# A change to a kernel

A Trainium2 kernel in raw Bass. Each change is traced through the code before it is run; then its result is given, and at the end why.

## The inputs

From the reference program:

~~~python
kernel_name = 'mk_flamingo_gated_d1_seqx_r4_0c01fd'
~~~

The reference program's inputs, by name, type and shape:

~~~text
x: float32 [16, 128, 256]
ctx_1024: float32 [16, 128, 256]
g_xattn: float32 [1]
g_ffn: float32 [1]
L0_xattn_igate_w: float32 [8, 768]
L0_xattn_igate_b: float32 [8]
L0_xattn_fgate_w: float32 [8, 768]
L0_xattn_fgate_b: float32 [8]
L0_xattn_norm_w: float32 [256]
L0_ffn_rw1: float32 [256, 1024]
L0_ffn_rb1: float32 [1024]
L0_ffn_rw2: float32 [1024, 8]
L0_ffn_rb2: float32 [8]
L0_ffn_ew1: float32 [8, 256, 1024]
L0_ffn_eb1: float32 [8, 1024]
L0_ffn_ew2: float32 [8, 1024, 256]
L0_ffn_eb2: float32 [8, 256]
~~~

## The kernel

This version passes the check below. Parts that the changes do not touch are left out, as marked.

~~~python
from contextlib import ExitStack
import numpy as np
import concourse.bass as bass
from concourse import mybir
ALU = mybir.AluOpType
ACT = mybir.ActivationFunctionType
AXX = mybir.AxisListType.X
F32 = mybir.dt.float32
F32R = mybir.dt.float32r
BF16 = mybir.dt.bfloat16
I32 = mybir.dt.int32
U32 = mybir.dt.uint32
P = 128
NB, S, C = 16, 128, 256
NH, DH = 8, 32
N = NB * S
H = 1024
NE, TOPK, CAP = 8, 2, 1024
KC = C // P
KH = H // P
PAIRS = NB // 2
TILES = (N * TOPK + NE * (P - 1)) // P
SLOTS = NE * CAP
EMPTY_ROW = SLOTS
# ... lines 25 to 31 stand in the diff
DEN_MAX = 1.0e18
GW = 32
NG = P // GW
class Count:
    def __init__(self, sem):
        self.sem, self.n = sem, 0
    def inc(self, ins):
        ins.then_inc(self.sem, 1)
        self.n += 1
# ... lines 41 to 51 left out
def has(p):
    return 0 <= p < PAIRS
def reached(eng, sem, value):
    if isinstance(value, int) and value <= 0:
        return
# ... lines 57 to 63 stand in the diff
    def dram(name, shape, dt):
        return nc.dram_tensor(name, shape, dt, kind="Internal").ap()
    m_dram = dram("m_dram", (NB, NH * S), F32)
    xf_tab = dram("xf_tab", (N + P, C), F32)
    meta_tab = dram("meta_tab", (SLOTS + P, 2), I32)
    with ExitStack() as stack:
        def sb(name, shape, dt=F32):
            return stack.enter_context(nc.sbuf_tensor(name, shape, dt))
        def sem(name):
            return stack.enter_context(nc.semaphore(name))
        ps = stack.enter_context(nc.psum_tensor("ps", [P, 8, 512], F32))
        cst_sb = sb("cst_sb", [P, 464])
# ... lines 76 to 84 stand in the diff
        far_i = sb("far_i", [P, P], BF16)
        tok_sb = sb("tok_sb", [P, NB], I32)
# ... lines 87 to 89 left out
        norm_sb = sb("norm_sb", [P, C])
        normg = sb("normg", [P, C])
        g2 = sb("g2", [P, 2])
        tg = sb("tg", [P, 2])
# ... lines 94 to 100 stand in the diff
        def part_at(name, shape, at, dt=F32):
            return nc.alloc_sbuf_tensor_at(name, shape, dt, offset=arena_at + at)
        W_BYTES = 4 * WS * KC * H
        LAST = 4 * (WS - 1) * KC * H
        w1h = part_at("w1h", [P, WS, KC, H], 0, F32R)
        w1l = part_at("w1l", [P, WS, KC, H], W_BYTES, F32R)
        w2h = part_at("w2h", [P, WS, KH, C], 2 * W_BYTES, F32R)
# ... lines 108 to 154 left out
        mask = sb("mask", [P, 2, NE], BF16)
        before = sb("before", [P, 2, NE], BF16)
        pm = sb("pm", [P, 2, 2, NE])
        pos = sb("pos", [P, 2, 2])
        over = sb("over", [P, 2, 2])
        slot = sb("slot", [P, 2, 2])
# ... lines 161 to 189 stand in the diff
        xTh = sb("xTh", [P, KC, P], F32R)
        xTl = sb("xTl", [P, KC, P], F32R)
        hTh = sb("hTh", [P, KH, P], F32R)
        hTl = sb("hTl", [P, KH, P], F32R)
        S4 = ps[:, 0:4, 0:256]
        O2 = ps[:, 4, 0:NH * (DH + 1)].rearrange("p (g n) -> p g n", g=2)
        O4 = O2.rearrange("p g (j d) -> p g j d", j=4)
        LGT = ps[:, 7, 0:2 * P]
# ... lines 198 to 203 stand in the diff
        M0 = (ps[:, 5:7, :], ps[:, bass.ds(4, 2, 3), :])
        GTS = ps[:, 6, 0:NB * 16].rearrange("p (b n) -> p b n", b=NB)
        FC = ps[:, 2, 2 * P:3 * P]
# ... lines 207 to 219 left out
        HP = ps[:, 0:2, :]
        HT = ps[:, 2:4, :].rearrange("p b (m t) -> p (b m) t", m=4)
        YP = ps[:, 4, 0:C]
        XT = ps[:, 5, 0:KC * P].rearrange("p (c t) -> p c t", c=KC)
# ... lines 224 to 228 left out
        raw_in = [sem(f"raw_in{part}") for part in range(2)]
        b2_in = sem("b2_in")
        rw1h_ready = sem("rw1h_ready")
        rw1l_ready = sem("rw1l_ready")
        w1h_ready = sem("w1h_ready")
        w1l_ready = sem("w1l_ready")
        w2h_ready = sem("w2h_ready")
        w2l_ready = sem("w2l_ready")
# ... lines 237 to 280 left out
        rows_out = sem("rows_out")
# ... lines 282 to 292 left out
        pfx_done = sem("pfx_done")
# ... lines 294 to 300 stand in the diff
        var_r, rstd_r = sem("var_r"), sem("rstd_r")
        dve_step = sem("dve_step")
        act_step = sem("act_step")
        metag_in = [sem(f"metag_in{u}") for u in range(UB)]
        metas_in = [sem(f"metas_in{u}") for u in range(UB)]
        gathered = [sem(f"gathered{u}") for u in range(UB)]
# ... lines 307 to 321 left out
        def consts(eng):
            eng.wait_ge(cst_in, 16 * N_CST)
# ... lines 324 to 340 stand in the diff
            return w[:, bass.ds(place, 1), :, :].rearrange("p a k n -> p (a k n)")
# ... lines 342 to 350 left out
        def _(sp):
# ... lines 352 to 363 left out
            sp.dma_start(tri[:], tri_in).then_inc(tri_in_s, 16)
            sp.dma_start(norm_sb[:], norm_w.partition_broadcast(P)).then_inc(norm_in, 16)
            sp.dma_start(g2[:, 0:1], g_x.partition_broadcast(P)).then_inc(norm_in, 16)
            sp.dma_start(g2[:, 1:2], g_f.partition_broadcast(P)).then_inc(norm_in, 16)
# ... lines 368 to 374 stand in the diff
            sp.dma_start(meta_tab, meta_init).then_inc(tables_init, 16)
            sp.wait_ge(setup_pool, 2)
            sp.dma_start(xf_tab[N:N + P, :], zeros[:]).then_inc(tables_init, 16)
            sp.dma_start(out[N:N + P, :], zeros[:]).then_inc(tables_init, 16)
# ... lines 379 to 386 left out
            def body(j):
                p = j - 2
                if j and has(j + 1):
                    sp.wait_ge(d_ready, 2 * j + 1)
                    load_m(j + 1, 0)
                if has(p):
                    sp.wait_ge(xf_ready, p + 1)
                    sp.dma_start(out[p * 2 * P:(p + 1) * 2 * P, :].rearrange("(b p) c -> p b c", p=P),
                                 xr[:]).then_inc(rows_out, 16)
                    sp.dma_start(xf_tab[p * 2 * P:(p + 1) * 2 * P, :].rearrange("(b p) c -> p b c", p=P),
                                 xf[:, p % 2, :, :]).then_inc(rows_out, 16)
# ... lines 398 to 414 stand in the diff
                return row, lambda: sp.dma_start(dst[:, u, :], meta_tab[bass.ds(row, P), :]).then_inc(s, 16)
            def for_gather(i, u, j):
                _, load = load_meta(i, u, meta_g, metag_in[u])
                reached(sp, gathered[u], 16 * j)
                load()
            def for_scatter(i, u, j):
                _, load = load_meta(i, u, meta_s, metas_in[u])
# ... lines 422 to 458 stand in the diff
            sp.wait_ge(rows_out, 32 * PAIRS)
        @block.tensor
        def _(pe):
            def transposes_T(g, *chunks):
                for c in chunks:
# ... lines 464 to 469 left out
                    for u in range(GB):
                        src = xn[:, g % 2, u, :] if c < 2 else pairs[:, 2 * g + u // 2, 2 + u % 2, :]
                        ins = pe.transpose(ps[:, c, u * P:(u + 1) * P], src[:, c % 2 * P:(c % 2 + 1) * P], ident[:])
# ... lines 473 to 526 left out
            def router_hidden(p, m):
# ... lines 528 to 534 left out
                for n, (w, t, k) in enumerate(terms):
                    ins = pe.matmul(RH(m), w[:, k, m * P:(m + 1) * P], t[:, k, :],
                                    start=(n == 0), stop=(n == len(terms) - 1))
                ins.then_inc(rh_done, 1)
            def router_logits(p):
                pe.wait_ge(rh_ready, KH * (p + 1))
                reached(pe, pfx_read, p)
                for half_of in range(2):
                    for n in range(NG):
                        m = NG * half_of + n
                        ins = pe.matmul(LGT[GW * n:GW * (n + 1), :], rw2_sb[:, m, :], hbuf[:, m, :],
                                        start=(half_of == 0), stop=(half_of == 1), tile_position=(0, GW * n))
                ins.then_inc(lgT_done, 1)
            def logits_back(p):
                pe.wait_ge(lgT_ready, p + 1)
                for b in range(2):
                    ins = pe.matmul(LG[:, b, :], lgT[:, b, :], fold[:, 0:NE], start=True, stop=True)
# ... lines 552 to 557 stand in the diff
                ins.then_inc(pfx_done, 1)
            def body(j):
# ... lines 560 to 639 left out
            pe.wait_ge(d_ready, 1)
# ... lines 641 to 652 stand in the diff
                for c in range(KC):
                    ins = pe.transpose(XT[:, c, :], xg[:, u, c * P:(c + 1) * P], ident[:])
# ... lines 655 to 661 stand in the diff
                    for q, (t, w, k) in enumerate(terms):
                        ins = pe.matmul(HP[:, n, :], t[:, k, :],
                                        w[:, bass.ds(place_of(code), 1), k, n * 512:(n + 1) * 512].rearrange("p a n -> p (a n)"),
                                        start=(q == 0), stop=(q == len(terms) - 1))
                ins.then_inc(l1_done, 1)
            def h_transpose(i):
                pe.wait_ge(h_act, i + 1)
                reached(pe, hpre_ready, 2 * i)
                for m in range(KH):
# ... lines 671 to 677 stand in the diff
                        pe.wait_ge(hTl_ready, 2 * i + m // 4 + 1)
                    for t, w in ((hTh, w2h), (hTh, w2l), (hTl, w2h)):
                        first, last = m == 0 and (t, w) == (hTh, w2h), m == KH - 1 and t is hTl
                        ins = pe.matmul(YP, t[:, m, :],
# ... lines 682 to 706 stand in the diff
            chain = Count(dve_step)
            def link(ins):
                chain.inc(ins)
                chain.wait(ve)
# ... lines 711 to 768 left out
            def rest_of_xfT(p):
                ve.wait_ge(xfT_ready, p + 1)
                ve.tensor_tensor(xfTl, ps[:, 5:7, 256:512],
                                 xfTh.bitcast(F32), ALU.subtract).then_inc(xfTl_ready, 1)
            def rest_of_rw1():
                late_consts(ve)
# ... lines 775 to 780 stand in the diff
                                 split_weights(w1h, place).bitcast(F32), ALU.subtract).then_inc(w1l_ready, 1)
            def rest_of_w2(e, place):
                ve.wait_ge(w2h_ready, e + 1)
                ve.tensor_tensor(split_weights(w2l, place), raw_weights(e % 2, 1),
                                 split_weights(w2h, place).bitcast(F32), ALU.subtract).then_inc(w2l_ready, 1)
# ... lines 786 to 830 left out
            def mark(p):
# ... lines 832 to 835 left out
                ve.tensor_tensor(before[:, 1, :], before[:, 0, :], mask[:, 0, :], ALU.add).then_inc(mask_ready, 1)
            def shares(p):
                ve.wait_ge(ee_ready, p + 1)
                link(ve.tensor_scalar(s1[:], ee[:], 1.0, None, ALU.add))
                link(ve.reciprocal(pr[:, :, 0:1], s1[:]))
                link(ve.tensor_tensor(pr[:, :, 1:2], ee[:], pr[:, :, 0:1], ALU.mult))
                ve.wait_ge(pfx_done, p + 1)
                ve.tensor_tensor(pm[:], oh[:], PFX.unsqueeze(2).broadcast_to([P, 2, 2, NE]),
                                 ALU.mult).then_inc(pfx_read, 1)
            def place(p):
                ve.wait_ge(pfx_read, p + 1)
                link(ve.tensor_reduce(pos[:], pm[:], AXX, ALU.add))
                link(ve.tensor_scalar(over[:], pos[:], float(CAP), float(4 * SLOTS), ALU.is_ge, ALU.mult))
# ... lines 849 to 856 left out
            def body(j):
# ... lines 858 to 867 left out
                if has(j - 1):
                    square_sums(j - 1)
                    denominators(j - 1)
# ... lines 871 to 876 stand in the diff
                    rest_of_xfT(j - 2)
# ... lines 878 to 887 left out
                if has(j - 1):
# ... lines 889 to 897 stand in the diff
            consts(ve)
            for c in range(2):
                link(ve.tensor_copy(w_gc[:, c, 0:16], w_gate[:, c, :]))
            ve.tensor_tensor(w_gc[:, 2:4, 0:16], w_gate[:, 2:4, :], w_gate[:, 4:6, :], ALU.add).then_inc(setup_dve, 1)
# ... lines 902 to 909 left out
            ve.tensor_scalar(far_i[:], ident, FAR, None, ALU.mult).then_inc(far_ready, 1)
            copy_gates(2)
            copy_gates(3)
            chain.restart(ve)
            gate_curves()
# ... lines 915 to 950 stand in the diff
                                 xTh[:].rearrange("p k t -> p (k t)").bitcast(F32), ALU.subtract).then_inc(xTl_ready, 1)
            def bias_h(i, e):
                for q in range(2):
                    if q == 0:
                        ve.wait_ge(ht_done, i + 1)
                    ms = slice(4 * q, 4 * q + 4)
                    ve.tensor_tensor(hpre[:, ms, :], HT[:, ms, :],
                                     b1[:, bass.ds(e, 1), ms].rearrange("p a m -> p (a m)").unsqueeze(2)
                                     .broadcast_to([P, 4, P]), ALU.add).then_inc(hpre_ready, 1)
            def rest_of_h(i):
                for q in range(2):
                    ve.wait_ge(hT_ready, 2 * i + q + 1)
                    ms = slice(4 * q, 4 * q + 4)
                    ve.scalar_tensor_tensor(hTl[:, ms, :], hpre[:, ms, :], 0.0, hTh[:, ms, :].bitcast(F32),
                                            ALU.max, ALU.subtract).then_inc(hTl_ready, 1)
            def bias_y(i, e):
                ve.wait_ge(l2_done, i + 1)
# ... lines 968 to 1000 stand in the diff
                for c in chunks:
                    act.wait_ge(t_done, copied(g, c))
                    act.activation(qk_chunk(g, c), ps[:, c, :].rearrange("p (a u t) -> p a u t", a=2, u=2),
                                   ACT.Copy).then_inc(qkT_ready, 1)
            def copy_v(p):
                act.wait_ge(vc_done, p + 1)
                for u in range(2):
                    ins = act.activation(v_of(2 * p + u)[:, :, 0:DH],
# ... lines 1009 to 1047 left out
            def split_rw1():
                late_consts(act)
                act.activation(rw1h.rearrange("p k h -> p (k h)"), hbuf[:].rearrange("p m t -> p (m t)"),
                               ACT.Copy).then_inc(rw1h_ready, 1)
            def split_off(part, e, place):
# ... lines 1053 to 1058 stand in the diff
            def body(j):
                def relus(p, *chunks):
# ... lines 1061 to 1068 left out
                relus(j - 3, 4, 5)
                if has(j - 1):
# ... lines 1071 to 1078 stand in the diff
                    decay(j, 1)
                relus(j - 2, 0)
                if has(j - 3):
                    gate_exp(j - 3)
                relus(j - 2, 1)
                if has(j):
# ... lines 1085 to 1094 stand in the diff
            copy_v(0)
            copy_T(2, 2, 3)
# ... lines 1097 to 1117 left out
            act.wait_ge(setup_pool, SETUP)
# ... lines 1119 to 1126 stand in the diff
                act.activation(xTh[:].rearrange("p k t -> p (k t)"), ps[:, 5, 0:KC * P], ACT.Copy).then_inc(xT_ready, 1)
            def copy_h(i):
                act.wait_ge(l1_done, i + 1)
                reached(act, ht_done, i)
                act.activation(h_sb, HP.rearrange("p b n -> p (b n)"), ACT.Copy).then_inc(h_act, 1)
            def relu_h(i):
                for q in range(2):
                    act.wait_ge(hpre_ready, 2 * i + q + 1)
                    if q == 0:
                        reached(act, l2_done, i)
                    ms = slice(4 * q, 4 * q + 4)
                    act.activation(hTh[:, ms, :], hpre[:, ms, :], ACT.Relu).then_inc(hT_ready, 1)
            def gate_y(i, u, j):
                act.wait_ge(yb_ready, i + 1)
# ... lines 1141 to 1166 stand in the diff
            pool.memset(zeros[:], 0.0).then_inc(setup_pool, 1)
            pool.memset(w_gc[:], 0.0).then_inc(setup_pool, 1)
            pool.memset(rw2_sb[:], 0.0).then_inc(setup_pool, 1)
            pool.memset(rb2_sb[:], 0.0).then_inc(setup_pool, 1)
# ... lines 1171 to 1175 left out
            def causal(p, u):
                pool_waits(pool, step, (m_bc_in[u], 16 * p))
                pool.affine_select(out=m_bc[:, u, :].rearrange("p (h s) -> p h s", h=NH),
                                   in_=m_bc[:, u, :].rearrange("p (h s) -> p h s", h=NH),
                                   pattern=[[0, NH], [1, S]], compare_op=ALU.is_ge, fill=FAR,
                                   base=0, channel_multiplier=-1).then_inc(masked, 1)
# ... lines 1182 to 1187 left out
            def body(j):
                if j and has(j):
                    causal(j, 1)
                if has(j - 1):
                    power(rs[:], vh[:], 16, var_h, rstd_h, j)
                if has(j + 1):
                    causal(j + 1, 0)
                if has(j - 4):
                    send_slots(j - 4)
                if has(j - 1):
                    power(rstd[:, 0, 0:2], vare[:, 0, 0:2], 2, var_r, rstd_r, j)
# ... lines 1199 to 1203 left out
                    pool.memset(v_part[g][:, :, :, DH], 1.0).then_inc(setup_pool, 1)
# ... lines 1205 to 1215 stand in the diff
                                        bass.IndirectOffsetOnAxis(meta_g[:, u, 0:1].bitcast(U32), 0),
                                        bounds_check=N + P - 1, oob_is_err=True).then_inc(gathered[u], 16)
# ... lines 1218 to 1223 left out
            def tile_body(j, first, left):
                for u in range(UB):
                    i = UB * j + u
                    if left is None or u + AHEAD < left:
                        gather(i + AHEAD, (u + AHEAD) % UB, j + (u + AHEAD) // UB)
# ... lines 1229 to 1235 stand in the diff
            with pool.Fori(1, TILES // UB - 2) as j:
                tile_body(j, False, None)
            tile_body(TILES // UB - 2, False, 2 * UB)
# ... lines 1239 to 1243 left out
def kernel(**inputs):
# ... lines 1245 to 1256 left out
    cst = _np.zeros((P, 464), _np.float32)
    cst[:, 0:P] = _np.eye(P)
    cst[:, P:2 * P] = -_np.triu(_np.ones((P, P)))
    cst[:, 256:264] = _np.arange(NE)
# ... lines 1261 to 1267 stand in the diff
    tri = _np.ones((P, 2, P), _np.float32)
    tri[:, 0, :] = _np.triu(_np.ones((P, P)), 1)
    a["tri"] = tri.astype(ml_dtypes.bfloat16)
# ... lines 1271 to 1284 left out
~~~

## The check

Each version is built for the chip and then run in the instruction-level simulator with its race detector on. The run must end, and the outputs must be finite and agree with the reference within bounds. A version can fail by a data race, a semaphore race, a deadlock, NaN or inf, wrong values, a read of memory that it has not written, or a refusal by the build. The simulator fills memory that was never written with NaN and refuses most reads of bytes that still belong to an earlier tile.

## Change 1, to the kernel above

~~~diff
--- before.py
+++ after.py
@@ -25,7 +25,11 @@
 UB = 3
 WS = 3
 AHEAD = 4
+NX = NE + 1
+EP = 6
+EARLY = EP * 2 * P * TOPK // NE // P
 assert TILES % UB == 0 and NB % 4 == 0 and PAIRS == NE
+assert EARLY == UB and (N * TOPK - EARLY * P + NE * (P - 1)) // P <= TILES - EARLY
 EPS_LN, EPS_DEN = 1e-5, 1e-6
 SCALE = float(DH) ** -0.5
 FAR = 1.0e30
@@ -57,7 +61,6 @@
     eng.wait_ge(sem, value)
 LAG = 4
 BODIES = PAIRS + LAG
-IDLE_MM = 56
 GB = 4
 def build(nc, x, ctx_in, g_x, g_f, wg, gb, norm_w, rw1, rb1t, rw2, rb2, ew1, eb1t, ew2, eb2,
           cst, tri_in, tokids, meta_init, out):
@@ -76,9 +79,11 @@
         ident = cst_sb[:, 0:P]
         triu_neg = cst_sb[:, P:2 * P]
         iota_e = cst_sb[:, 256:256 + NE]
-        blk_thr = cst_sb[0:1, 264:272]
-        exp_row = cst_sb[0:1, 272:280]
-        tile_id = cst_sb[0:1, 280:280 + TILES]
+        blk_thr = cst_sb[:, 264:272]
+        exp_row = cst_sb[:, 272:280]
+        tile_of = cst_sb[:, 280:281]
+        row_of_tile = cst_sb[:, 281:282]
+        follows = cst_sb[:, 282:282 + NX]
         fold = cst_sb[:, 320:336]
         cmat = cst_sb[:, 336:464]
         tri = sb("tri", [P, 2, P], BF16)
@@ -94,7 +99,7 @@
         rb1_sb = sb("rb1_sb", [P, KH])
         rw2_sb = sb("rw2_sb", [P, KH, GW])
         rb2_sb = sb("rb2_sb", [P, 1])
-        b1 = sb("b1", [P, NE, KH])
+        b1 = sb("b1", [P, NX, KH])
         pairs = sb("pairs", [P, PAIRS, 8, C])
         arena_at = (nc.sbuf_base + 31) // 32 * 32
         sb("arena", [P, 4 * WS * KC * H])
@@ -161,29 +166,31 @@
         slot_i = sb("slot_i", [P, 2, 4], I32)
         meta = sb("meta", [P, 2, 4, 2], I32)
         gT = d_sb[:].rearrange("p a n -> p (a n)").rearrange("p (g n) -> p g n", g=NB // GB)
-        cnt = sb("cnt", [1, NE])
-        blk = sb("blk", [1, NE, 8])
-        nblk = sb("nblk", [1, NE])
-        ones_r = sb("ones_r", [1, NE])
-        end = sb("end", [1, NE])
-        start = sb("start", [1, NE])
-        base = sb("base", [1, NE])
-        plan = part_at("plan", [P, 4, 512], LAST)
-        ge, gs, inr, rowc = (plan[0:1, q, 0:TILES * NE].rearrange("p (t e) -> p t e", e=NE) for q in range(4))
-        eidx = sb("eidx", [1, TILES])
-        rsum = sb("rsum", [1, TILES])
-        emp = sb("emp", [1, TILES])
-        sched_row = sb("sched_row", [1, TILES], I32)
-        sched_e = sb("sched_e", [1, TILES], I32)
-        sched_code = sb("sched_code", [1, TILES], I32)
-        after1 = sb("after1", [1, TILES])
-        after2 = sb("after2", [1, TILES])
+        top_n = sb("top_n", [P, NE])
+        top_v = sb("top_v", [P, NE])
+        top_i = sb("top_i", [P, NE], U32)
+        top_f = sb("top_f", [P, 1])
+        done_rows = sb("done_rows", [P, NE])
+        first_row = sb("first_row", [P, NX])
+        cnt = sb("cnt", [P, NX])
+        blk = sb("blk", [P, NX, 8])
+        nblk = sb("nblk", [P, NX])
+        ones_r = sb("ones_r", [P, NX])
+        end = sb("end", [P, NX])
+        start = sb("start", [P, NX])
+        base = sb("base", [P, NX])
+        ge, inr, rowc, aft = (sb(f"plan{q}", [P, NX]) for q in range(4))
+        rsum = sb("rsum", [P, 1])
+        asum = sb("asum", [P, 1])
+        plan = sb("plan", [P, 3])
+        sched = sb("sched", [1, 3, TILES], I32)
+        sched_row, sched_code, sched_pos = (sched[:, q, :] for q in range(3))
         meta_g = sb("meta_g", [P, UB, 2], I32)
         meta_s = sb("meta_s", [P, UB, 2], I32)
         w_raw = pairs[:, 0:4, :, :].rearrange("p (s l) m c -> p s l (m c)", s=2)
         work = pairs[:, 4:8, :, :].rearrange("p a m c -> p (a m c)")
-        b2 = work[:, 0:NE * C].rearrange("p (e c) -> p e c", e=NE)
-        xg, y = (work[:, q:q + UB * C].rearrange("p (u c) -> p u c", u=UB) for q in (NE * C, NE * C + UB * C))
+        b2 = work[:, 0:NX * C].rearrange("p (e c) -> p e c", e=NX)
+        xg, y = (work[:, q:q + UB * C].rearrange("p (u c) -> p u c", u=UB) for q in (NX * C, NX * C + UB * C))
         h_sb = work[:, 4096:5120]
         hpre = work[:, 5120:6144].rearrange("p (m t) -> p m t", m=KH)
         yb = work[:, 6144:6144 + C]
@@ -198,6 +205,7 @@
         LG = ps[:, 7, 256:256 + 2 * NE].rearrange("p (b e) -> p b e", b=2)
         PFX = ps[:, 7, 384:384 + 2 * NE].rearrange("p (b e) -> p b e", b=2)
         CNT = ps[:, 7, 448:448 + NE]
+        PLAN = ps[0:1, 7, 0:3 * P].rearrange("p (q t) -> p q t", q=3)
         T4 = ps[:, 5:7, 256:512].rearrange("p k (b t) -> p k b t", b=2)
         def VC(p):
             return ps[:, 6 if p in (5, 7) else 7, :].rearrange("p (b n) -> p b n", b=2)
@@ -294,7 +302,9 @@
         pfx_read = sem("pfx_read")
         slots_ready = sem("slots_ready")
         slots_sent = [sem(f"slots_sent{q}") for q in range(2)]
-        cnt_done = sem("cnt_done")
+        top_ready = sem("top_ready")
+        plan_ready = sem("plan_ready")
+        plan_done = sem("plan_done")
         sched_ready = sem("sched_ready")
         var_x, rstd_x = sem("var_x"), sem("rstd_x")
         var_h, rstd_h = sem("var_h"), sem("rstd_h")
@@ -324,17 +334,17 @@
         def late_consts(eng):
             eng.wait_ge(late_in, 16 * N_LATE)
         def tile_code(eng, i):
-            return eng.value_load(sched_code[0:1, bass.ds(i, 1)], min_val=0, max_val=3 * NE - 1)
+            return eng.value_load(sched_code[0:1, bass.ds(i, 1)], min_val=0, max_val=3 * NX - 1)
         def place_of(code):
-            return code % NE % WS
-        def load_weights(eng, e, place, parts=(0, 1)):
+            return code % NX % WS
+        def load_weights(eng, pos, expert, place, parts=(0, 1)):
             for part in parts:
-                if not (isinstance(e, int) and e == 0):
-                    eng.wait_ge(raw_in[part], 16 * e)
+                if not (isinstance(pos, int) and pos == 0):
+                    eng.wait_ge(raw_in[part], 16 * pos)
                 src, n = ((ew1, KC), (ew2, KH))[part]
                 rows = w_raw[:, bass.ds(place, 1), part, :].rearrange("p a n -> p (a n)")
                 eng.dma_start(rows.rearrange("p (k n) -> p k n", k=n),
-                              src[bass.ds(e, 1), :, :].rearrange("a (k p) n -> p (a k) n", p=P)).then_inc(raw_in[part], 16)
+                              src[bass.ds(expert, 1), :, :].rearrange("a (k p) n -> p (a k) n", p=P)).then_inc(raw_in[part], 16)
         def raw_weights(place, part):
             return w_raw[:, bass.ds(place, 1), part, :].rearrange("p a n -> p (a n)")
         def split_weights(w, place):
@@ -368,7 +378,7 @@
             sp.wait_ge(setup_pool, 4)
             for dst, src in ((tok_sb[:], tokids), (rb1_sb[:], rb1t),
                              (rw2_sb[:, :, 0:NE], rw2.rearrange("(m p) e -> p m e", p=P)),
-                             (rb2_sb[0:NE, :], rb2.unsqueeze(1)), (b1[:], eb1t),
+                             (rb2_sb[0:NE, :], rb2.unsqueeze(1)), (b1[:, 1:NX, :], eb1t),
                              (hbuf[:].rearrange("p m t -> p (m t)").rearrange("p (k h) -> p k h", k=KC),
                               rw1.rearrange("(k p) h -> p k h", p=P))):
                 sp.dma_start(dst, src).then_inc(late_in, 16)
@@ -398,17 +408,28 @@
                 if j and has(j + 1):
                     sp.wait_ge(d_ready, 2 * j + 2)
                     load_m(j + 1, 1)
-                if p in (1, PAIRS - 2):
-                    load_weights(sp, int(p > 1), int(p > 1))
-            for j in range(PAIRS + 2):
+            for j in range(PAIRS + 1):
                 body(j)
-            sp.dma_start(b2.rearrange("p e c -> p (e c)"),
+            sp.wait_ge(top_ready, 1)
+            top = sp.value_load(top_i[0:1, 0:1].bitcast(I32), min_val=0, max_val=NE - 1)
+            load_weights(sp, 0, top, 0)
+            sp.dma_start(b1[:, 0:1, :], eb1t[:, bass.ds(top, 1), :]).then_inc(b2_in, 16)
+            body(PAIRS + 1)
+            sp.dma_start(b2[:, 0, :], eb2[bass.ds(top, 1), :].rearrange("a c -> (a c)").partition_broadcast(P)).then_inc(b2_in, 16)
+            sp.dma_start(b2[:, 1:NX, :].rearrange("p e c -> p (e c)"),
                          eb2.rearrange("e c -> (e c)").partition_broadcast(P)).then_inc(b2_in, 16)
+            load_weights(sp, 1, 0, 1)
+            for q in range(2):
+                sp.wait_ge(slots_sent[q], 16 * 4 * EP // 2)
+            top_rows = meta_tab[0:SLOTS, :].rearrange("(e c) a -> e c a", c=CAP)[bass.ds(top, 1), :, :]
+            for dst, s in ((meta_g, metag_in), (meta_s, metas_in)):
+                for i in range(EARLY):
+                    sp.dma_start(dst[:, i, :], top_rows[:, i * P:(i + 1) * P, :].rearrange("e c a -> (e c) a")).then_inc(s[i], 16)
+            sp.wait_ge(gathered[0], 16)
             sp.wait_ge(w1l_ready, 1)
-            load_weights(sp, 2, 0, (0,))
+            load_weights(sp, 2, 1, 0, (0,))
             for q in range(2):
                 sp.wait_ge(slots_sent[q], 16 * 4 * PAIRS // 2)
-            sp.dma_start(meta_g[:, 0, :], meta_tab[0:P, :]).then_inc(metag_in[0], 16)
             sp.wait_ge(sched_ready, 1)
             def load_meta(i, u, dst, s):
                 row = sp.value_load(sched_row[0:1, bass.ds(i, 1)], min_val=0, max_val=SLOTS)
@@ -422,37 +443,35 @@
                 reached(sp, scattered[u], 16 * j)
                 load()
             def refill(i, part):
-                e = sp.value_load(sched_e[0:1, bass.ds(i, 1)], min_val=0, max_val=NE - 5)
+                e = sp.value_load(sched_pos[0:1, bass.ds(i, 1)], min_val=0, max_val=NX - 5)
                 sp.wait_ge((w1l_ready, w2l_ready)[part], e + 3)
-                load_weights(sp, e + 4, e % 2, (part,))
-            def tile_body(j, first, left):
-                before_code = None if first else tile_code(sp, UB * j - 1)
+                load_weights(sp, e + 4, e + 3, e % 2, (part,))
+            def tile_body(j, left):
+                before_code = tile_code(sp, UB * j - 1)
                 for u in range(UB):
                     i = UB * j + u
                     code = tile_code(sp, i)
                     if left is None or u + AHEAD < left:
                         for_gather(i + AHEAD, (u + AHEAD) % UB, j + (u + AHEAD) // UB)
                     for_scatter(i, u, j)
-                    if first and u == 0:
-                        for part, ready in enumerate((w1l_ready, w2l_ready)):
-                            sp.wait_ge(ready, 2)
-                            load_weights(sp, 3, 1, (part,))
-                    if before_code is not None:
-                        with sp.If(before_code >= 2 * NE):
-                            refill(i - 1, 1)
-                    with sp.If(code >= 2 * NE):
+                    with sp.If(before_code >= 2 * NX):
+                        refill(i - 1, 1)
+                    with sp.If(code >= 2 * NX):
                         refill(i, 0)
                     before_code = code
-            for_gather(1, 1, 0)
-            for_gather(2, 2, 0)
+            for i in range(EARLY, EARLY + AHEAD):
+                for_gather(i, i % UB, i // UB)
             sp.wait_ge(w2l_ready, 1)
-            load_weights(sp, 2, 0, (1,))
-            for_gather(3, 0, 1)
-            tile_body(0, True, None)
+            load_weights(sp, 2, 1, 0, (1,))
+            for part, ready in enumerate((w1l_ready, w2l_ready)):
+                sp.wait_ge(ready, 2)
+                load_weights(sp, 3, 2, 1, (part,))
+            sp.wait_ge(w1l_ready, 3)
+            load_weights(sp, 4, 3, 0, (0,))
             with sp.Fori(1, TILES // UB - 2) as j:
-                tile_body(j, False, None)
-            tile_body(TILES // UB - 2, False, 2 * UB)
-            tile_body(TILES // UB - 1, False, UB)
+                tile_body(j, None)
+            tile_body(TILES // UB - 2, 2 * UB)
+            tile_body(TILES // UB - 1, UB)
             for u in range(UB):
                 sp.wait_ge(scattered[u], 16 * (TILES // UB))
                 sp.wait_ge(metas_in[u], 16 * (TILES // UB))
@@ -552,6 +571,9 @@
                 ins.then_inc(lg_done, 1)
             def prefix(p):
                 pe.wait_ge(mask_ready, p + 1)
+                if p in (EP - 1, PAIRS - 1):
+                    pe.matmul(CNT, tri[:, 1, :], before[:, 1, :], start=True, stop=False)
+                    pe.matmul(CNT, tri[:, 1, :], mask[:, 1, :], start=False, stop=True)
                 for b in range(2):
                     pe.matmul(PFX[:, b, :], tri[:, 0, :], mask[:, b, :], start=True, stop=False)
                     ins = pe.matmul(PFX[:, b, :], tri[:, 1, :], before[:, b, :], start=False, stop=True)
@@ -641,12 +663,6 @@
             pe.transpose(MT, m_sb[:], ident[:]).then_inc(mt_done, 1)
             for j in range(BODIES):
                 body(j)
-            pe.wait_ge(slots_ready, PAIRS)
-            pe.matmul(CNT, tri[:, 1, :], before[:, 0, :], start=True, stop=True).then_inc(cnt_done, 1)
-            for q in range(IDLE_MM):
-                pe.matmul(ps[:, 6, :].rearrange("p (a n) -> p a n", a=2), tri[:, 1, :],
-                          tri[:].rearrange("p a n -> p (a n)").unsqueeze(1).broadcast_to([P, 2, 2 * P]),
-                          start=True, stop=True)
             def x_transpose(i, u, j):
                 pe.wait_ge(gathered[u], 16 * (j + 1))
                 reached(pe, xTl_ready, i)
@@ -655,7 +671,7 @@
                 ins.then_inc(xt_done, 1)
             def layer1(i, code):
                 pe.wait_ge(xTl_ready, i + 1)
-                pe.wait_ge(w1l_ready, code % NE + 1)
+                pe.wait_ge(w1l_ready, code % NX + 1)
                 reached(pe, h_act, i)
                 terms = [(t, w, k) for t, w in ((xTh, w1h), (xTh, w1l), (xTl, w1h)) for k in range(KC)]
                 for n in range(2):
@@ -671,7 +687,7 @@
                     ins = pe.transpose(HT[:, m, :], h_sb[:, m * P:(m + 1) * P], ident[:])
                 ins.then_inc(ht_done, 1)
             def layer2(i, code):
-                pe.wait_ge(w2l_ready, code % NE + 1)
+                pe.wait_ge(w2l_ready, code % NX + 1)
                 reached(pe, yb_ready, i)
                 for m in range(KH):
                     if m % 4 == 0:
@@ -682,25 +698,39 @@
                                         w[:, bass.ds(place_of(code), 1), m, :].rearrange("p a n -> p (a n)"),
                                         start=first, stop=last)
                 ins.then_inc(l2_done, 1)
-            def tile_body(j, first, last):
+            def plan_rows():
+                pe.wait_ge(plan_ready, 1)
+                for q in range(3):
+                    ins = pe.matmul(PLAN[:, q, :], plan[:, q:q + 1], ident[:], start=True, stop=True)
+                ins.then_inc(plan_done, 1)
+            def tile_body(j, last):
                 for u in range(UB):
                     i = UB * j + u
-                    before_code = None if first and u == 0 else tile_code(pe, i - 1)
+                    before_code = tile_code(pe, i - 1)
                     next_code = None if last and u == UB - 1 else tile_code(pe, i + 1)
                     if next_code is not None:
                         x_transpose(i + 1, (u + 1) % UB, j + (u + 1) // UB)
-                    if before_code is not None:
-                        layer2(i - 1, before_code)
+                    layer2(i - 1, before_code)
                     h_transpose(i)
                     if next_code is not None:
                         layer1(i + 1, next_code)
             x_transpose(0, 0, 0)
             layer1(0, 0)
-            pe.wait_ge(sched_ready, 1)
-            tile_body(0, True, False)
+            for i in range(EARLY):
+                x_transpose(i + 1, (i + 1) % UB, (i + 1) // UB)
+                if i:
+                    layer2(i - 1, 0)
+                h_transpose(i)
+                if i == 0:
+                    plan_rows()
+                if i + 1 < EARLY:
+                    layer1(i + 1, 0)
+                else:
+                    pe.wait_ge(sched_ready, 1)
+                    layer1(i + 1, tile_code(pe, i + 1))
             with pe.Fori(1, TILES // UB - 1) as j:
-                tile_body(j, False, False)
-            tile_body(TILES // UB - 1, False, True)
+                tile_body(j, False)
+            tile_body(TILES // UB - 1, True)
             layer2(TILES - 1, tile_code(pe, TILES - 1))
         @block.vector
         def _(ve):
@@ -775,6 +805,21 @@
                 ve.wait_ge(rw1h_ready, 1)
                 ve.tensor_tensor(rw1l.rearrange("p k h -> p (k h)"), hbuf[:].rearrange("p m t -> p (m t)"),
                                  rw1h.rearrange("p k h -> p (k h)").bitcast(F32), ALU.subtract).then_inc(rw1l_ready, 1)
+            def round_w1(e, place):
+                ve.wait_ge(raw_in[0], 16 * (e + 1))
+                ve.tensor_copy(split_weights(w1h, place), raw_weights(e % 2, 0)).then_inc(w1h_ready, 1)
+            def fullest():
+                ve.wait_ge(pfx_done, EP)
+                link(ve.tensor_copy(top_n[:], CNT))
+                link(ve.max(top_v[:], top_n[:]))
+                ve.max_index(top_i[:], top_v[:], top_n[:]).then_inc(top_ready, 1)
+                ve.wait_ge(top_ready, 1)
+                link(ve.tensor_copy(top_f[:], top_i[:, 0:1]))
+                link(ve.tensor_scalar(done_rows[:], iota_e, top_f[:, 0:1], float(EARLY * P), ALU.is_equal, ALU.mult))
+                ve.memset(first_row[:, 0:1], 0.0)
+                ve.memset(cnt[:, 0:1], float(P))
+                link(ve.memset(ones_r[:], 1.0))
+                link(ve.tensor_tensor(first_row[:, 1:NX], exp_row, done_rows[:], ALU.add))
             def rest_of_w1(e, place):
                 ve.wait_ge(w1h_ready, e + 1)
                 ve.tensor_tensor(split_weights(w1l, place), raw_weights(e % 2, 0),
@@ -871,6 +916,8 @@
                     head_var(j - 1)
                 if has(j - 4):
                     place(j - 4)
+                if j == PAIRS + 2:
+                    rest_of_w1(0, 0)
                 if has(j - 1):
                     weigh_heads(j - 1)
                 if has(j - 2):
@@ -889,9 +936,11 @@
                     residual(j - 1)
                     res_var(j - 1)
                 if j == PAIRS + 1:
-                    rest_of_w1(0, 0)
+                    round_w1(0, 0)
                 if has(j - 3):
                     shares(j - 3)
+                if j - 3 == EP - 1:
+                    fullest()
             ve.wait_ge(setup_pool, 6)
             group_var(0)
             norm_group(0)
@@ -915,36 +964,27 @@
             rest_of_rw1()
             for j in range(BODIES):
                 body(j)
-            ve.wait_ge(cnt_done, 1)
-            link(ve.tensor_copy(cnt[:], CNT[0:1, :]))
-            link(ve.tensor_tensor(blk[:], cnt[:].unsqueeze(2).broadcast_to([1, NE, 8]),
-                                  blk_thr[:].unsqueeze(1).broadcast_to([1, NE, 8]), ALU.is_gt))
-            link(ve.tensor_reduce(nblk[:], blk[:], AXX, ALU.add))
-            link(ve.memset(ones_r[:], 1.0))
-            link(ve.tensor_tensor_scan(end[:], ones_r[:], nblk[:], 0.0, ALU.mult, ALU.add))
-            link(ve.tensor_tensor(start[:], end[:], nblk[:], ALU.subtract))
-            link(ve.scalar_tensor_tensor(base[:], start[:], -float(P), exp_row[:], ALU.mult, ALU.add))
-            def over_e(a):
-                return a.unsqueeze(1).broadcast_to([1, TILES, NE])
-            ti = tile_id[:].unsqueeze(2).broadcast_to([1, TILES, NE])
-            link(ve.tensor_tensor(ge, ti, over_e(end[:]), ALU.is_ge))
-            link(ve.tensor_tensor(gs, ti, over_e(start[:]), ALU.is_ge))
-            link(ve.tensor_tensor(inr, gs, ge, ALU.subtract))
-            link(ve.tensor_reduce(eidx[:], ge, AXX, ALU.add))
-            link(ve.tensor_tensor(ge, ti, over_e(start[:]), ALU.is_equal))
-            link(ve.tensor_reduce(after1[:], ge[:, :, 0:NE - 2], AXX, ALU.add))
-            link(ve.tensor_reduce(after2[:], ge[:, :, 0:NE - 4], AXX, ALU.add))
-            link(ve.tensor_tensor(after1[:], after1[:], after2[:], ALU.add))
-            link(ve.scalar_tensor_tensor(rowc, ti, float(P), over_e(base[:]), ALU.mult, ALU.add))
-            link(ve.tensor_tensor(rowc, rowc, inr, ALU.mult))
-            link(ve.tensor_reduce(rsum[:], rowc, AXX, ALU.add))
-            link(ve.tensor_scalar(emp[:], eidx[:], float(NE), float(EMPTY_ROW), ALU.is_ge, ALU.mult))
-            link(ve.tensor_tensor(sched_row[:], rsum[:], emp[:], ALU.add))
-            link(ve.tensor_scalar(eidx[:], eidx[:], float(NE - 1), None, ALU.min))
-            link(ve.tensor_copy(sched_e[:], eidx[:]))
-            ve.scalar_tensor_tensor(sched_code[:], after1[:], float(NE), eidx[:],
-                                    ALU.mult, ALU.add).then_inc(sched_ready, 1)
-            ve.wait_ge(sched_ready, 1)
+            def plan_tiles():
+                link(ve.scalar_tensor_tensor(cnt[:, 1:NX], CNT, float(CAP), done_rows[:], ALU.min, ALU.subtract))
+                link(ve.tensor_tensor(blk[:], cnt[:].unsqueeze(2).broadcast_to([P, NX, 8]),
+                                      blk_thr.unsqueeze(1).broadcast_to([P, NX, 8]), ALU.is_gt))
+                link(ve.tensor_reduce(nblk[:], blk[:], AXX, ALU.add))
+                link(ve.tensor_tensor_scan(end[:], ones_r[:], nblk[:], 0.0, ALU.mult, ALU.add))
+                chain.inc(ve.tensor_scalar(ge[:], end[:], tile_of, None, ALU.is_le))
+                link(ve.tensor_tensor(start[:], end[:], nblk[:], ALU.subtract))
+                chain.inc(ve.scalar_tensor_tensor(base[:], start[:], -float(P), first_row[:], ALU.mult, ALU.add))
+                chain.inc(ve.scalar_tensor_tensor(inr[:], start[:], tile_of, ge[:], ALU.is_le, ALU.subtract))
+                chain.inc(ve.scalar_tensor_tensor(aft[:], start[:], tile_of, follows, ALU.is_equal, ALU.mult))
+                link(ve.tensor_reduce(plan[:, 2:3], ge[:, 0:NE], AXX, ALU.add))
+                chain.inc(ve.tensor_reduce(asum[:], aft[:], AXX, ALU.add))
+                link(ve.scalar_tensor_tensor(rowc[:], base[:], row_of_tile, inr[:], ALU.add, ALU.mult))
+                chain.inc(ve.tensor_tensor(plan[:, 1:2], asum[:], plan[:, 2:3], ALU.add))
+                link(ve.tensor_reduce(rsum[:], rowc[:], AXX, ALU.add))
+                ve.scalar_tensor_tensor(plan[:, 0:1], ge[:, NE:NX], float(EMPTY_ROW), rsum[:],
+                                        ALU.mult, ALU.add).then_inc(plan_ready, 1)
+            def plan_to_ints():
+                ve.wait_ge(plan_done, 1)
+                ve.tensor_copy(sched[:], PLAN[:, :, 0:TILES]).then_inc(sched_ready, 1)
             def rest_of_x(i):
                 ve.wait_ge(xT_ready, i + 1)
                 ve.tensor_tensor(xTl[:].rearrange("p k t -> p (k t)"), ps[:, 5, 0:KC * P],
@@ -968,33 +1008,44 @@
                 reached(ve, y_ready, i)
                 ve.tensor_tensor(yb, YP, b2[:, bass.ds(e, 1), :].rearrange("p a c -> p (a c)"),
                                  ALU.add).then_inc(yb_ready, 1)
-            def tile_body(j, first, last):
-                before_code = None if first else tile_code(ve, UB * j - 1)
+            def tile_body(j, last):
+                before_code = tile_code(ve, UB * j - 1)
                 for u in range(UB):
                     i = UB * j + u
                     code = tile_code(ve, i)
                     if not (last and u == UB - 1):
                         rest_of_x(i + 1)
-                    if before_code is not None:
-                        bias_y(i - 1, before_code % NE)
-                    bias_h(i, code % NE)
+                    bias_y(i - 1, before_code % NX)
+                    bias_h(i, code % NX)
                     rest_of_h(i)
-                    if before_code is not None:
-                        with ve.If(before_code >= NE):
-                            rest_of_w2(before_code % NE + 2, place_of(before_code + 2))
-                    with ve.If(code >= NE):
-                        rest_of_w1(code % NE + 2, place_of(code + 2))
+                    with ve.If(before_code >= NX):
+                        rest_of_w2(before_code % NX + 2, place_of(before_code + 2))
+                    with ve.If(code >= NX):
+                        rest_of_w1(code % NX + 2, place_of(code + 2))
                     before_code = code
-            rest_of_w2(0, 0)
-            ve.wait_ge(b2_in, 16)
-            rest_of_w1(1, 1)
             rest_of_x(0)
-            rest_of_w2(1, 1)
-            tile_body(0, True, False)
+            plan_tiles()
+            ve.wait_ge(b2_in, 48)
+            for i in range(EARLY):
+                rest_of_x(i + 1)
+                if i:
+                    bias_y(i - 1, 0)
+                bias_h(i, 0)
+                if i == 0:
+                    plan_to_ints()
+                    rest_of_w2(0, 0)
+                rest_of_h(i)
+                if i == 0:
+                    rest_of_w1(1, 1)
+                elif i == 1:
+                    rest_of_w2(1, 1)
+                else:
+                    rest_of_w1(2, 2)
+            ve.wait_ge(sched_ready, 1)
             with ve.Fori(1, TILES // UB - 1) as j:
-                tile_body(j, False, False)
-            tile_body(TILES // UB - 1, False, True)
-            bias_y(TILES - 1, tile_code(ve, TILES - 1) % NE)
+                tile_body(j, False)
+            tile_body(TILES // UB - 1, True)
+            bias_y(TILES - 1, tile_code(ve, TILES - 1) % NX)
         @block.scalar
         def _(act):
             def copy_T(g, *chunks):
@@ -1053,6 +1104,13 @@
                 act.wait_ge(raw_in[part], 16 * (e + 1))
                 w, ready = ((w1h, w1h_ready), (w2h, w2h_ready))[part]
                 act.activation(split_weights(w, place), raw_weights(e % 2, part), ACT.Copy).then_inc(ready, 1)
+            def split_off_half(part, e, place, half_of):
+                act.wait_ge(raw_in[part], 16 * (e + 1))
+                w, ready = ((w1h, w1h_ready), (w2h, w2h_ready))[part]
+                cols = slice(half_of * KC * H // 2, (half_of + 1) * KC * H // 2)
+                ins = act.activation(split_weights(w, place)[:, cols], raw_weights(e % 2, part)[:, cols], ACT.Copy)
+                if half_of:
+                    ins.then_inc(ready, 1)
             def gate_exp(p):
                 act.wait_ge(diff_ready, p + 1)
                 act.activation(ee[:], dd[:], ACT.Exp).then_inc(ee_ready, 1)
@@ -1071,8 +1129,12 @@
                     square_o(j - 1, 1)
                     copy_o(j - 1, 1)
                 relus(j - 3, 6, 7)
+                if j == PAIRS + 2:
+                    split_off_half(1, 0, 0, 0)
                 if has(j - 3):
                     copy_lgT(j - 3)
+                if j == PAIRS + 2:
+                    split_off_half(1, 0, 0, 1)
                 if has(j - 2):
                     copy_xfT(j - 2)
                 if j and has(j):
@@ -1085,10 +1147,6 @@
                     copy_o(j, 0)
                     square_o(j, 0)
                 relus(j - 2, 2, 3)
-                if j == PAIRS:
-                    split_off(0, 0, 0)
-                if j == PAIRS + 2:
-                    split_off(1, 0, 0)
             copy_T(0, 2, 3)
             copy_T(1, 2, 3)
             copy_T(0, 0, 1)
@@ -1119,8 +1177,6 @@
             for j in range(BODIES):
                 body(j)
             act.wait_ge(rh_done, KH * PAIRS)
-            split_off(0, 1, 1)
-            split_off(1, 1, 1)
             def copy_x(i):
                 act.wait_ge(xt_done, i + 1)
                 reached(act, l1_done, i)
@@ -1141,26 +1197,34 @@
                 act.wait_ge(metas_in[u], 16 * (j + 1))
                 act.activation(y[:, u, :], yb, ACT.Copy,
                                scale=meta_s[:, u, 1:2].bitcast(F32)).then_inc(y_ready, 1)
-            def tile_body(j, first, last):
+            def tile_body(j, last):
                 for u in range(UB):
                     i = UB * j + u
                     code = tile_code(act, i)
                     copy_h(i)
                     if not (last and u == UB - 1):
                         copy_x(i + 1)
-                    with act.If(code >= NE):
-                        split_off(0, code % NE + 2, place_of(code + 2))
-                    if not (first and u == 0):
-                        gate_y(i - 1, (u - 1) % UB, j if u else j - 1)
+                    with act.If(code >= NX):
+                        split_off(0, code % NX + 2, place_of(code + 2))
+                    gate_y(i - 1, (u - 1) % UB, j if u else j - 1)
                     relu_h(i)
-                    with act.If(code >= NE):
-                        split_off(1, code % NE + 2, place_of(code + 2))
+                    with act.If(code >= NX):
+                        split_off(1, code % NX + 2, place_of(code + 2))
             copy_x(0)
+            for i in range(EARLY):
+                copy_h(i)
+                copy_x(i + 1)
+                if i != 1:
+                    split_off(0, (1, None, 2)[i], (1, None, 2)[i])
+                if i:
+                    gate_y(i - 1, i - 1, 0)
+                relu_h(i)
+                if i != 1:
+                    split_off(1, (1, None, 2)[i], (1, None, 2)[i])
             act.wait_ge(sched_ready, 1)
-            tile_body(0, True, False)
             with act.Fori(1, TILES // UB - 1) as j:
-                tile_body(j, False, False)
-            tile_body(TILES // UB - 1, False, True)
+                tile_body(j, False)
+            tile_body(TILES // UB - 1, True)
             gate_y(TILES - 1, UB - 1, TILES // UB - 1)
         @block.gpsimd
         def _(pool):
@@ -1205,11 +1269,6 @@
             pool.wait_ge(setup_dve, 1)
             pool.wait_ge(tables_init, 48)
             step.restart(pool)
-            for j in range(BODIES):
-                body(j)
-            for q in range(2):
-                pool.wait_ge(slots_sent[q], 16 * 4 * PAIRS // 2)
-            pool.wait_ge(rows_out, 32 * PAIRS)
             def gather(i, u, j):
                 pool_waits(pool, step, (metag_in[u], 16 * (j + 1)), (xt_done, i - 2))
                 pool.indirect_dma_start(xg[:, u, :], None, xf_tab,
@@ -1229,7 +1288,13 @@
                     if not (first and u == 0):
                         scatter(i - 1, (u - 1) % UB, j if u else j - 1)
                 step.restart(pool)
-            for i in range(AHEAD):
+            for j in range(BODIES):
+                body(j)
+                if j == PAIRS + 1:
+                    pool.wait_ge(rows_out, 32 * PAIRS)
+                if j > PAIRS:
+                    gather(j - PAIRS - 1, j - PAIRS - 1, 0)
+            for i in range(EARLY, AHEAD):
                 gather(i, i % UB, i // UB)
             step.restart(pool)
             tile_body(0, True, None)
@@ -1261,7 +1326,9 @@
     cst[:, 264:272] = _np.arange(8) * P
     cst[:, 264] = -1
     cst[:, 272:280] = _np.arange(NE) * CAP
-    cst[:, 280:280 + TILES] = _np.arange(TILES)
+    cst[:, 280] = _np.arange(P) - (EARLY - 1)
+    cst[:, 281] = P * cst[:, 280]
+    cst[:, 282:282 + NX] = NX * ((_np.arange(NX) + 2 < NX) + 0.0 + (_np.arange(NX) + 4 < NX))
     cst[:, 320:336] = _np.tile(_np.eye(GW, 16), (NG, 1))
     cst[:, 336:464] = _np.eye(P) - _np.kron(_np.eye(P // DH), _np.ones((DH, DH))) / DH
     a["cst"] = cst
~~~

### Trace

1. Hunks in order.
- Constants: `NX = 9`, `EP = 6`, `EARLY`; `IDLE_MM` removed.
- `cst_sb` columns 264–290 redefined, read on all partitions; `b1` gets 9 entries.
- Plan buffers become `[P, ...]`; `top_*`, `sched` are new; `b2`, `xg`, `y` move inside `work`.
- `PLAN` in PSUM bank 7; semaphores `top_ready`, `plan_ready`, `plan_done` replace `cnt_done`.
- `load_weights` takes position and expert.
- SP: weights of expert `top`, six early meta loads, new refill order.
- PE: `CNT` matmuls inside `prefix`, `plan_rows`, unrolled early tiles.
- DVE: `round_w1`, `fullest`, `plan_tiles`, `plan_to_ints`, early tiles.
- ACT: `split_off_half`, early tiles.
- Pool: gathers 0–2 inside the bodies.
- Host constants.

2. Sizes. `TILES` = 5112//128 = 39. `EARLY` = 3072//8//128 = 3 = `UB`. The second assert gives 4728//128 = 36 <= 36. `b2` is work 0–2303, `xg` 2304–3071, `y` 3072–3839, and `h_sb` starts at 4096: no overlap. SBUF growth is small, and the total cannot be formed.

3. Are three full blocks of `top` present after six pairs? 12·128·2 = 3072 assignments over 8 experts put at least 384 on the fullest. Its rows 0–383 of `meta_tab` are then fixed, and later pairs take positions from 384.

4. Can `slots_sent[q] >= 192` be met by pair 6? Pool issues `send_slots(6)` at j=10, after `gather(0)` at j=9, which waits `metag_in[0] >= 16`. SP raises that only after both waits of 192. The early sends alone meet it.

5. Is there a cycle around Pool's wait at j=9? `send_slots(5)` precedes it. `rows_out` needs SP `body(9)`, which follows `top_ready` from DVE body 8. The last `power` call, `has(j - 1)`, is at j=8. DVE body 9 ends in `round_w1`, waiting on a load SP has already issued. The printed lines give no cycle.

6. Weights and their memory. `w_raw` slot 0 is pairs 0–1, loaded after `body(8)`. Slot 1 is pairs 2–3, loaded after `body(9)`. `b2` and `xg` lie in pairs 4–5, written after `xf_ready` 8. `w1h_ready` is raised to 1 by DVE. ACT's next increment follows `copy_h(0)`, hence `l1_done` 1, hence `w1l_ready` 1. That order holds. `b2_in` gets 3·16 and DVE waits 48. ACT now writes `w2h` place 0 before `copy_lgT(7)` and `gate_exp(7)`; the arena aliases of that place are left out, so nothing is concluded.

7. Plan arithmetic. Position 0 has `cnt` 128 against thresholds -1, 128, ..., giving one block, at tile 2 (`tile_of` = 0). Its code is 18 + 0. At i=3, `before_code` is 18: SP loads position 4 part 1, and DVE runs `rest_of_w2(2, 2)`, which the early loop did not do. ACT's `split_off(1, 2, 2)` at i=2 supplies it. SP loaded position 4 part 0 by hand. Top's later blocks start at `first_row` + 384. Past the last end, `ge[:, 8]` gives row 8192, and the position stays 8. The final code is at most 26.

8. `plan_tiles` chaining. `ge` is only counted, and the next `link` waits for it too; `base`, `inr`, `aft` are covered by the link on `plan[:, 2:3]`; `asum` by the link on `rowc`. `plan[:, 1:2]` is covered by the link on `rsum`, before `plan_ready`. Each operand is complete before use. `CNT` is the single PSUM input of its instruction, as the Trainium skill's PSUM page demands. `PLAN` is a K=128, M=1, N=128 matmul into one bank.

9. Early tiles. PE `layer1(1, 0)` waits `xTl_ready` 2, from `rest_of_x(1)`. `layer2(0)` waits `w2l_ready` 1, from DVE i=0. `x_transpose(3)` waits `gathered[0] >= 32`, which needs `sched_ready`, raised at DVE i=0. SP's `w1l_ready >= 3` comes at DVE i=2, and ACT's split of position 2 needs raw loads already issued. The last loop trips match: `metas_in` gets 1 + 12 increments per slot, equal to 39/3. These counts close.

10. Dropping `pe.wait_ge(slots_ready, PAIRS)`: does `layer1(0)` still follow all body reads? It waits `xTl_ready` 1, raised by `rest_of_x(0)` after every DVE body, itself after `copy_x(0)`, after every ACT body. Bank 5 for `x_transpose(0)` was last read by ACT's `relu(7, 6)`, after `rest_of_xfT(7)`. PE issues `router_logits(7)` earlier, which waits for all 64 relus of hidden work built from that data. Closed.

11. `CNT` in bank 7 at p=5. `prefix(5)` writes columns 448–455, then `PFX`, and `pfx_done` reaches 6 on the last matmul. Both groups are closed in sequence, so the `start=True` clearing is harmless. DVE body 8 then runs `shares(5)`, whose multiply ends in `.then_inc(pfx_read, 1)`, making 6. After that comes `fullest()`: `link(ve.tensor_copy(top_n[:], CNT))`, a second read of bank 7.

12. What keeps PE out of bank 7 during that read? `router_logits(6)` does `pe.wait_ge(rh_ready, KH * (p + 1))`, 56, and `reached(pe, pfx_read, p)`, 6. It writes `LGT`, bank 7 columns 0–255, across all four quadrants. `pfx_read` = 6 is raised one instruction before the `CNT` copy, so it no longer covers the last DVE read of the bank.

13. Does `rh_ready` 56 imply the copy? The last relus of pair 6 are ACT's `relus(j - 3, 6, 7)` at j=9. They need the hidden matmuls, which need `rest_of_xfT(6)`, in DVE body 8 before `shares(5)`. ACT's body 8 needs `diff_ready` and hidden results, none shown to come after `fullest`. `top_ready` is waited on by SP and DVE only. No printed edge puts the copy before the `LGT` write.

14. Could PE body 9 hold an earlier wait that follows `fullest`? Its lines (560–639) are left out. ACT at j=9 copies `lgT` of pair 6 before `xfT` of pair 7, which is consistent with logits first but does not prove it. The PSUM page states that a TensorE write and a VectorE read of one bank × quadrant collide even at disjoint columns. The existing `pfx_read` wait guards disjoint columns (`PFX` against `LGT`) in this way.

15. Timing softens it: five hidden chunks probably lie between `prefix(5)` and `router_logits(6)`, while the copy follows shortly after the multiply. A detector judging by ordering would still report it; one judging only by overlap might not.

16. The second `CNT` read, in `plan_tiles`, is safe: the next bank 7 write is `PLAN`, after `plan_ready`. The one open place is the `fullest` read against `router_logits(6)`. Arithmetic, waits and operands otherwise close, apart from the hidden arena aliases. The forecast is a PSUM bank conflict, held with moderate confidence because the PE body is not printed.

Verdict before the run: it fails with a data race (chance of passing: 44 in 100).

### Result

The version failed with a data race.

~~~text
PsumBankConflict: PSUM bank conflict (core 0): PE WRITE(ps) and the earlier DVE READ(ps) both use PSUM bank 7, partitions 0-31, and nothing orders them: the earlier instruction is DVE instruction #331 and engine PE is only synchronized with DVE instructions through #330.
Prior Instruction I-4698 : DVE TensorCopy wait:S[pfx_done]>=6 out=[dt.float32@top_n_set:[[8, 128], [1, 8]]] in=[dt.float32@ps_set+4032:[[4096, 128], [1, 8]]]  update:S[dve_step]++1
Current Instruction I-2513 :  PE Matmult wait:S[pfx_read]>=6 out=[dt.float32@ps_set+3584:[[4096, 32], [1, 256]]] in=[dt.float32@hbuf_set:[[2048, 128], [1, 256]], dt.float32@rw2_sb_set:[[256, 128], [1, 32]]] start_tensor_calc=True stop_tensor_calc=False tile_size=(128, 32) tile_position=(0, 0) 
~~~

## Trying a fix

Step 12 already found this. DVE #331, the `top_n` copy of `CNT`, waits `pfx_done` 6; #330 raises `pfx_read` to 6, all that PE's `LGT` matmul awaits in bank 7. The repair puts the copy before that increment, so the existing wait covers both reads.

~~~diff
--- before.py
+++ after.py
@@ -810,6 +810,4 @@
                 ve.tensor_copy(split_weights(w1h, place), raw_weights(e % 2, 0)).then_inc(w1h_ready, 1)
             def fullest():
-                ve.wait_ge(pfx_done, EP)
-                link(ve.tensor_copy(top_n[:], CNT))
                 link(ve.max(top_v[:], top_n[:]))
                 ve.max_index(top_i[:], top_v[:], top_n[:]).then_inc(top_ready, 1)
@@ -886,4 +884,6 @@
                 link(ve.tensor_tensor(pr[:, :, 1:2], ee[:], pr[:, :, 0:1], ALU.mult))
                 ve.wait_ge(pfx_done, p + 1)
+                if p == EP - 1:
+                    link(ve.tensor_copy(top_n[:], CNT))
                 ve.tensor_tensor(pm[:], oh[:], PFX.unsqueeze(2).broadcast_to([P, 2, 2, NE]),
                                  ALU.mult).then_inc(pfx_read, 1)
~~~

In `shares(5)` the copy now waits for `pfx_done` 6 and completes through `link` before the multiply raises `pfx_read` to 6, so `router_logits(6)` follows both reads of bank 7. No semaphore total changes, no wait is added on PE, and `top_n` still precedes `ve.max`. The later `CNT` read is closed by `plan_ready`. The remaining risk is a fault this one hid, most likely in the left-out arena aliases of `w2h` place 0, now written earlier by ACT. Chance of passing: 77 in 100.

The patched version passed the check.

The run confirms the cure; the patched version was not run on a chip. It keeps the whole change. The multiply of `shares(5)`, and `router_logits(6)` behind it, now wait for the copy. The feared `w2h` fault did not show. Besides the `pfx_read` wait, `router_logits` has `pe.wait_ge(rh_ready, KH * (p + 1))`, which did not order the copy.

## Why change 1 failed

The rule is on the Trainium skill's PSUM page: a TensorE write and a VectorE read in one bank and quadrant at the same time collide, even at disjoint columns. Before the change the `PFX` read carried the `pfx_read` increment itself, and `CNT` was read only after all bodies. The page reports wrong read data and status 1004. A chip would be exposed if the two overlapped in time; whether they would is not run.

The trace in hindsight. The deciding step is 12; step 11 placed the copy and step 14 supplied the collision rule. These side remarks are wrong, and none bears on the fault. Step 5 says DVE body 9 ends in `round_w1`, but `shares(6)` follows it there. Step 6 puts the whole `w2h` write before `copy_lgT(7)`, but the second `split_off_half` comes after it. Step 7 starts the later blocks of `top` at `first_row` + 384, but `first_row` already holds `exp_row` plus the 384 of `done_rows`. The result settles the doubt of steps 13 and 14, which rested on the left-out PE lines: no hidden wait covers the copy. It also settles step 15: the checker reports missing order. The patched version passed with the `plan_tiles` read of `CNT` unchanged, as step 16 judged, and with the lines behind step 6's hidden arena aliases unchanged.

To carry over. When a change adds a read of a PSUM bank, check that the next TensorE write to the same bank and quadrant is ordered after the last read, disjoint columns included. A wait on an increment raised before that read does not order it.
